# A change to a kernel

A Trainium2 kernel in Tile for eight cores. Each change is traced through the code before it is run; then its result is given, and at the end why.

## The kernel

This version passes the check below.

~~~python
import concourse.bass as bass
from concourse import mybir
from concourse.libnrt import (
    PhysicalAddress,
    get_dma_mask_from_physical,
    logical_to_physical_core_id,
)
BF = mybir.dt.bfloat16
F32 = mybir.dt.float32
U32 = mybir.dt.uint32
ACT = mybir.ActivationFunctionType
ALU = mybir.AluOpType
AX = mybir.AxisListType
ET = mybir.EngineType
MESH = ("core_a", "core_b", "hbm")
def input_shard_spec():
    return {"x": (MESH, None, None), "ctx_768": (MESH, None, None)}
def run(tasks):
    now, done, ready = 0.0, {}, {}
    live = list(tasks)
    while live:
        best = None
        for i, (name, gen, deps) in enumerate(live):
            if any(d not in done for d in deps):
                continue
            r = max([ready.get(name, 0.0)] + [done[d] for d in deps])
            key = (max(r, now), i)
            if best is None or key < best[0]:
                best = (key, i)
        (t, _), i = best
        name, gen, deps = live[i]
        try:
            pe, lat = next(gen)
            now = t + pe
            ready[name] = now + lat
        except StopIteration:
            done[name] = ready.get(name, now)
            live.pop(i)
def kernel(tc, ins, outs):
    nc = tc.nc
    x, ctx = ins["x"], ins["ctx_768"]
    out = outs[0]
    B, S, D, M, C, E, H = 4, 256, 256, 77, 192, 16, 128
    NT = 8
    RG = [list(range(8))]
    with (
        tc.sbuf_pool(name="const", bufs=1) as cp,
        tc.sbuf_pool(name="act", bufs=1) as ap_,
        tc.sbuf_pool(name="work", bufs=2) as wp,
    ):
        xs = ap_.tile([128, NT, D], BF, name="xs")
        ctxs = ap_.tile([M, B, C], BF, name="ctxs")
        recv = ap_.tile([128, 8, NT, D], BF, name="recv")
        ob = ap_.tile([128, NT, D], BF, name="ob")
        wq = cp.tile([128, 2, 512], BF, name="wq")
        wk = cp.tile([128, 2, 512], BF, name="wk")
        wv = cp.tile([128, 2, 512], BF, name="wv")
        wo = cp.tile([128, 4, D], BF, name="wo")
        bo = cp.tile([128, D], BF, name="bo")
        gx = cp.tile([128, 1], BF, name="gx")
        gf = cp.tile([128, 1], BF, name="gf")
        wg = cp.tile([E, D], BF, name="wg")
        w1 = cp.tile([128, E, 2, 256], BF, name="w1")
        w2 = cp.tile([128, E, D], BF, name="w2")
        ws1 = cp.tile([128, 2, 512], BF, name="ws1")
        ws2 = cp.tile([128, 2, D], BF, name="ws2")
        xv = x.rearrange("b (t p) d -> p (b t) d", p=128)
        def load_x(b):
            nc.sync.dma_start(out=xs[:, 2 * b : 2 * b + 2, :], in_=xv[:, 2 * b : 2 * b + 2, :])
        def load_kv(eng, w, n):
            eng.dma_start(out=w[:, 0, :], in_=ins[n][0:128, :])
            eng.dma_start(out=w[0:64, 1, :], in_=ins[n][128:192, :])
        warm = cp.tile([128, 1], F32, name="warm")
        nc.vector.memset(warm[:], 0.0)
        load_x(0)
        nc.scalar.dma_start(out=ctxs[:], in_=ctx.rearrange("b m c -> m b c"))
        nc.scalar.activation(warm[:], warm[:], ACT.Exp)
        load_kv(nc.sync, wk, "L0_xattn_Wk")
        nc.scalar.dma_start(out=wq[:], in_=ins["L0_xattn_Wq"].rearrange("(k p) n -> p k n", p=128))
        for b in range(1, B):
            load_x(b)
        load_kv(nc.sync, wv, "L0_xattn_Wv")
        nc.gpsimd.dma_start(out=gx[:], in_=ins["g_xattn"][None, :].to_broadcast([128, 1]))
        nc.gpsimd.dma_start(out=gf[:], in_=ins["g_ffn"][None, :].to_broadcast([128, 1]))
        nc.gpsimd.dma_start(out=bo[:], in_=ins["L0_xattn_bout"][None, :].to_broadcast([128, D]))
        nc.sync.dma_start(out=wg[:], in_=ins["L0_ffn_Wg"][:, :])
        nc.sync.dma_start(out=wo[:], in_=ins["L0_xattn_Wout"].rearrange("(k p) n -> p k n", p=128))
        nc.sync.dma_start(out=ws1[:], in_=ins["L0_ffn_Ws1"].rearrange("(k p) n -> p k n", p=128))
        nc.sync.dma_start(out=ws2[:], in_=ins["L0_ffn_Ws2"].rearrange("(k p) n -> p k n", p=128))
        for q in range(4):
            es = slice(4 * q, 4 * q + 4)
            nc.sync.dma_start(out=w1[:, es], in_=ins["L0_ffn_W1"][es].rearrange("e (k p) n -> p e k n", p=128))
            nc.sync.dma_start(out=w2[:, es], in_=ins["L0_ffn_W2"][es].rearrange("e p n -> p e n"))
        xnT = ap_.tile([128, 2, NT * 128], BF, name="xnT")
        xn2T = ap_.tile([128, 2, NT * 128], BF, name="xn2T")
        ctxT = ap_.tile([128, 2, B * M], BF, name="ctxT")
        kT = ap_.tile([128, 4, B * M], BF, name="kT")
        vs = ap_.tile([M, B, 8, 65], BF, name="vs")
        cwb = ap_.tile([128, B, E, 256], BF, name="cwb")
        lg = ap_.tile([128, NT, E], F32, name="lg")
        mx = ap_.tile([128, NT, 8], F32, name="mx")
        mi = ap_.tile([128, NT, 8], U32, name="mi")
        negms = [ap_.tile([128, 2, 128], BF, name=f"negm{b}") for b in range(B)]
        qT = ap_.tile([128, 4, NT * 128], BF, name="qT")
        wgT = ap_.tile([128, 2, E], F32, name="wgT")
        cwT = ap_.tile([E, NT * 128], BF, name="cwT")
        ident = cp.tile([128, 128], BF, name="ident")
        identf = cp.tile([128, 128], F32, name="identf")
        sel = cp.tile([128, 4, M], BF, name="sel")
        bt = cp.tile([128, D], F32, name="bt")
        xb = ap_.tile([128, NT, D], F32, name="xb")
        mhalf = cp.tile([128, 2], F32, name="mhalf")
        iota = cp.tile([128, E], F32, name="iota")
        tgx = cp.tile([128, 1], F32, name="tgx")
        tgf = cp.tile([128, 1], F32, name="tgf")
        nc.vector.memset(ident[:], 1.0)
        nc.vector.memset(mhalf[:], -0.5)
        nc.gpsimd.affine_select(
            out=ident[:], in_=ident[:], pattern=[[-1, 128]], compare_op=ALU.is_equal,
            fill=0.0, base=0, channel_multiplier=1,
        )
        nc.vector.memset(sel[:], 1.0)
        for t in negms:
            nc.vector.memset(t[:], 0.0)
        nc.vector.memset(vs[:, :, :, 64:65], 1.0)
        def late_consts():
            for r in (slice(0, 64), slice(64, 128)):
                nc.gpsimd.affine_select(
                    out=sel[r], in_=sel[r], pattern=[[-1, 4], [0, M]], compare_op=ALU.is_equal,
                    fill=0.0, base=0, channel_multiplier=1,
                )
            nc.gpsimd.tensor_copy(identf[:], ident[:])
            nc.gpsimd.iota(iota[:], pattern=[[1, E]], base=0, channel_multiplier=0,
                           allow_small_or_imprecise_dtypes=True)
        dram = nc.dram_tensor("cw_scratch", [B, E, 256], BF)
        with (
            tc.collective(replica_groups=RG, shared_outs=[recv[:]], sems=B) as cc,
            tc.psum_pool(name="ps", bufs=1) as pp,
        ):
            def bank(shape, dt, name):
                return pp.tile(shape, dt, tag="mm", bufs=6, name=name)
            def stats(src, t0, n, tag):
                st = wp.tile([128, n, 6], F32, tag="st" + tag, bufs=4)
                mv = wp.tile([128, n, 2], F32, tag="mv" + tag, bufs=4)
                rs = wp.tile([128, n], F32, tag="rs" + tag, bufs=4)
                for i in range(n):
                    nc.vector.bn_stats(st[:, i, :], src[:, t0 + i, :])
                for i in range(n):
                    nc.vector.bn_aggr(mv[:, i, :], st[:, i, :])
                nc.vector.tensor_scalar(rs[:], mv[:, :, 1], 1e-5, None, ALU.add)
                nc.gpsimd.tensor_tensor(rs[:], rs[:], mhalf[:, 0:n], ALU.pow)
                return mv, rs
            def norm1(b):
                mv, rs = stats(xs, 2 * b, 2, "a")
                yield
                xn = wp.tile([128, 2, D], BF, tag="xn", bufs=4)
                for i in range(2):
                    nc.vector.tensor_scalar(xn[:, i, :], xs[:, 2 * b + i, :], mv[:, i, 0:1], rs[:, i : i + 1], ALU.subtract, ALU.mult)
                yield xn
            def context():
                for b in range(B):
                    tp = bank([128, 2, 128], BF, "tpc")
                    nc.tensor.transpose(tp[:, 0, 0:M], ctxs[:, b, 0:128], ident[0:M, 0:M])
                    nc.tensor.transpose(tp[0:64, 1, 0:M], ctxs[:, b, 128:192], ident[0:M, 0:M])
                    nc.scalar.copy(ctxT[:, 0, b * M : (b + 1) * M], tp[:, 0, 0:M])
                    nc.scalar.copy(ctxT[0:64, 1, b * M : (b + 1) * M], tp[0:64, 1, 0:M])
                yield 0.6, 0.6
                for c in range(4):
                    ps = bank([128, 512], F32, "psk")
                    nc.tensor.matmul(ps[:, 0 : B * M], lhsT=wk[:, 0, c * 128 : (c + 1) * 128], rhs=ctxT[:, 0, :], start=True, stop=False)
                    nc.tensor.matmul(ps[:, 0 : B * M], lhsT=wk[0:64, 1, c * 128 : (c + 1) * 128], rhs=ctxT[0:64, 1, :], start=False, stop=True)
                    nc.scalar.activation(kT[:, c, :], ps[:, 0 : B * M], ACT.Copy, scale=0.125)
                    yield 0.4, 0.0
            def values(b):
                ps = bank([128, 512], F32, "psv")
                nc.tensor.matmul(ps[0:M, :], lhsT=ctxT[:, 0, b * M : (b + 1) * M], rhs=wv[:, 0, :], start=True, stop=False)
                nc.tensor.matmul(ps[0:M, :], lhsT=ctxT[0:64, 1, b * M : (b + 1) * M], rhs=wv[0:64, 1, :], start=False, stop=True)
                nc.scalar.copy(vs[:, b, :, 0:64], ps[0:M, :].rearrange("p (h d) -> p h d", d=64))
            def gate_weights():
                tpg = bank([128, 2, 128], BF, "tpg")
                for k in range(2):
                    nc.tensor.transpose(tpg[:, k, 0:E], wg[:, k * 128 : (k + 1) * 128], ident[0:E, 0:E])
                nc.scalar.copy(wgT[:], tpg[:, :, 0:E])
            state = {}
            def scores(b, xn):
                tok = slice(b * 256, (b + 1) * 256)
                cm = slice(b * M, (b + 1) * M)
                tp = bank([128, 2, 256], BF, "tpx")
                for i in range(2):
                    for k in range(2):
                        nc.tensor.transpose(tp[:, k, i * 128 : (i + 1) * 128], xn[:, i, k * 128 : (k + 1) * 128], ident[:])
                nc.scalar.copy(xnT[:, :, tok], tp[:])
                yield 0.3, 0.9
                for c2 in range(2):
                    ps = bank([128, 2, 256], F32, "psq")
                    for j in range(2):
                        c = 2 * c2 + j
                        for k in range(2):
                            nc.tensor.matmul(ps[:, j, :], lhsT=wq[:, k, c * 128 : (c + 1) * 128], rhs=xnT[:, k, tok], start=(k == 0), stop=(k == 1))
                    (nc.scalar.copy, nc.vector.tensor_copy)[c2](qT[:, 2 * c2 : 2 * c2 + 2, tok], ps[:])
                    yield 0.5, 0.9 * c2
                negm = negms[b]
                for i in range(2):
                    tt = slice(b * 256 + i * 128, b * 256 + (i + 1) * 128)
                    pss = [bank([128, 512], F32, f"psd{hp}") for hp in range(2)]
                    for c in range(4):
                        for hp in range(2):
                            r = slice(64 * hp, 64 * hp + 64)
                            nc.tensor.matmul(pss[hp][:, c * M : (c + 1) * M], lhsT=qT[r, c, tt], rhs=kT[r, c, cm], start=True, stop=True)
                    for hp in range(2):
                        nc.vector.tensor_reduce(
                            negm[:, i, 64 * hp : 64 * hp + 4],
                            pss[hp][:, 0 : 4 * M].rearrange("p (c m) -> p c m", m=M),
                            axis=AX.X, op=ALU.max, negate=True,
                        )
                    yield 0.25, 1.3 * i
                tpm = bank([128, 2, 128], BF, "tpm")
                for i in range(2):
                    nc.tensor.transpose(tpm[:, i, :], negm[:, i, :], ident[:])
                nmT = wp.tile([128, 256], BF, tag="nmT", bufs=4)
                nc.vector.tensor_copy(nmT[:], tpm[:].rearrange("p a b -> p (a b)"))
                yield 0.1, 0.6
                pT = wp.tile([M, 2, 4, 256], BF, tag="pT", bufs=4)
                for c2 in range(2):
                    sts = [bank([128, 2, 256], F32, f"sT{hp}") for hp in range(2)]
                    for j in range(2):
                        c = 2 * c2 + j
                        for hp in range(2):
                            r = slice(64 * hp, 64 * hp + 64)
                            nc.tensor.matmul(sts[hp][0:M, j, :], lhsT=kT[r, c, cm], rhs=qT[r, c, tok], start=True, stop=False)
                        for hp in range(2):
                            r = slice(64 * hp, 64 * hp + 64)
                            nc.tensor.matmul(sts[hp][0:M, j, :], lhsT=sel[r, c, :], rhs=nmT[r, :], start=False, stop=True)
                    for hp in range(2):
                        nc.scalar.activation(pT[:, hp, 2 * c2 : 2 * c2 + 2, :], sts[hp][0:M], ACT.Exp)
                    yield 0.55, 1.2 * c2
                state[b] = pT
            def attend(b):
                tok = slice(b * 256, (b + 1) * 256)
                pT = state[b]
                oT = wp.tile([128, 4, 256], BF, tag="oT", bufs=4)
                ons = []
                for i in range(2):
                    it = slice(i * 128, (i + 1) * 128)
                    on = wp.tile([128, 4, 2, 64], BF, tag="on", bufs=4)
                    for hp in range(2):
                        po = bank([128, 4, 65], F32, f"po{hp}")
                        for c in range(4):
                            nc.tensor.matmul(po[:, c, :], lhsT=pT[:, hp, c, it], rhs=vs[:, b, 2 * c + hp, :], start=True, stop=True)
                        rc = wp.tile([128, 4, 1], F32, tag="rc", bufs=4)
                        nc.vector.reciprocal(rc[:], po[:, :, 64:65])
                        nc.vector.tensor_tensor(on[:, :, hp, :], po[:, :, 0:64], rc[:].to_broadcast([128, 4, 64]), ALU.mult)
                    ons.append(on)
                    yield 0.27, 1.2 * i
                for i in range(2):
                    it = slice(i * 128, (i + 1) * 128)
                    tpo = bank([128, 4, 128], BF, "tpo")
                    for c in range(4):
                        nc.tensor.transpose(tpo[:, c, :], ons[i][:, c, :, :].rearrange("p a d -> p (a d)"), ident[:])
                    nc.scalar.copy(oT[:, :, it], tpo[:])
                yield 0.5, 1.0
                ys = bank([128, 2, 256], F32, "psy")
                for i in range(2):
                    it = slice(i * 128, (i + 1) * 128)
                    for c in range(4):
                        nc.tensor.matmul(ys[:, i, :], lhsT=oT[:, c, it], rhs=wo[:, c, :], start=(c == 0), stop=(c == 3))
                    nc.vector.scalar_tensor_tensor(
                        xb[:, 2 * b + i, :], ys[:, i, :], tgx[:], xb[:, 2 * b + i, :], ALU.mult, ALU.add)
                mv, rs = stats(xb, 2 * b, 2, "b")
                xn2 = wp.tile([128, 2, D], F32, tag="xn2", bufs=2)
                yield 1.0, 2.2
                for i in range(2):
                    nc.vector.tensor_scalar(xn2[:, i, :], xb[:, 2 * b + i, :], mv[:, i, 0:1], rs[:, i : i + 1], ALU.subtract, ALU.mult)
                yield 0.0, 0.8
                tp = bank([128, 2, 256], F32, "tpy")
                for i in range(2):
                    for k in range(2):
                        nc.tensor.transpose(tp[:, k, i * 128 : (i + 1) * 128], xn2[:, i, k * 128 : (k + 1) * 128], identf[:])
                xf = wp.tile([128, 2, 256], F32, tag="xf", bufs=2)
                nc.scalar.copy(xf[:], tp[:])
                nc.vector.tensor_copy(xn2T[:, :, tok], xf[:])
                yield 1.0, 0.8
                ps = bank([128, 2, E], F32, "psr")
                for i in range(2):
                    for k in range(2):
                        nc.tensor.matmul(ps[:, i, :], lhsT=xf[:, k, i * 128 : (i + 1) * 128], rhs=wgT[:, k, :], start=(k == 0), stop=(k == 1))
                t2 = slice(2 * b, 2 * b + 2)
                bc = [128, 2, E]
                nc.vector.tensor_copy(lg[:, t2, :], ps[:])
                for i in range(2 * b, 2 * b + 2):
                    nc.vector.max(mx[:, i, :], lg[:, i, :])
                    nc.vector.max_index(mi[:, i, :], mx[:, i, :], lg[:, i, :])
                mf = wp.tile([128, 2, 2], F32, tag="mf")
                ex = wp.tile(bc, F32, tag="ex")
                e1 = wp.tile(bc, F32, tag="e1")
                sm = wp.tile([128, 2, 1], F32, tag="sm")
                m0 = wp.tile(bc, F32, tag="m0")
                m1 = wp.tile(bc, F32, tag="m1")
                cw = wp.tile(bc, BF, tag="cw")
                nc.vector.tensor_tensor(ex[:], lg[:, t2, :], mx[:, t2, 0:1].to_broadcast(bc), ALU.subtract)
                nc.scalar.activation(ex[:], ex[:], ACT.Tanh, scale=0.5)
                nc.vector.tensor_copy(mf[:], mi[:, t2, 0:2])
                io = iota[:, None, :].to_broadcast(bc)
                nc.vector.tensor_tensor(m0[:], io, mf[:, :, 0:1].to_broadcast(bc), ALU.is_equal)
                nc.vector.tensor_tensor(m1[:], io, mf[:, :, 1:2].to_broadcast(bc), ALU.is_equal)
                nc.vector.tensor_tensor(m0[:], m0[:], m1[:], ALU.add)
                nc.vector.tensor_scalar(e1[:], ex[:], -1.0, 1.0, ALU.mult, ALU.add)
                nc.vector.reciprocal(e1[:], e1[:])
                nc.vector.scalar_tensor_tensor(ex[:], ex[:], 1.0, e1[:], ALU.add, ALU.mult)
                nc.vector.tensor_reduce(sm[:], ex[:], axis=AX.X, op=ALU.add)
                nc.vector.reciprocal(sm[:], sm[:])
                nc.vector.tensor_tensor(m0[:], m0[:], sm[:].to_broadcast(bc), ALU.mult)
                nc.vector.tensor_tensor(cw[:], ex[:], m0[:], ALU.mult)
                yield 0.1, 3.0
                tpw = bank([128, 2, 128], BF, "tpw")
                for i in range(2):
                    nc.tensor.transpose(tpw[0:E, i, :], cw[:, i, :], ident[:])
                nc.vector.tensor_copy(cwT[:, tok], tpw[0:E].rearrange("p a b -> p (a b)"))
                nc.sync.dma_start(out=dram[b], in_=cwT[:, tok])
                for q in range(2):
                    nc.sync.dma_start(
                        out=cwb[:, b, 8 * q : 8 * q + 8, :],
                        in_=dram[b, 8 * q : 8 * q + 8][None].to_broadcast([128, 8, 256]),
                    )
                yield 0.1, 0.0
            zs = {}
            def moe(b):
                tk = slice(b * 256, (b + 1) * 256)
                z = pp.tile([128, 2, D], F32, tag="z", bufs=2, name="z")
                zs[b] = z
                pend = None
                def down(last):
                    hh, wds = pend
                    for j in range(2):
                        for i in range(2):
                            nc.tensor.matmul(
                                z[:, i, :], lhsT=hh[:, j, i * 128 : (i + 1) * 128], rhs=wds[j],
                                start=(u == 1 and j == 0 and i == 0), stop=(last and j == 1), skip_group_check=True,
                            )
                for u in range(9):
                    es = [E, E + 1] if u == 0 else [2 * u - 2, 2 * u - 1]
                    pg = bank([128, 2, 256], F32, "g")
                    pu = bank([128, 2, 256], F32, "u")
                    wds = []
                    for ps, off in ((pg, 1), (pu, 0)):
                        for j, e in enumerate(es):
                            for k in range(2):
                                if e < E:
                                    w = w1[:, e, k, off * 128 : off * 128 + 128]
                                else:
                                    w = ws1[:, k, off * 256 + j * 128 : off * 256 + j * 128 + 128]
                                nc.tensor.matmul(ps[:, j, :], lhsT=w, rhs=xn2T[:, k, tk], start=(k == 0), stop=(k == 1))
                    wds = [w2[:, e, :] if e < E else ws2[:, j, :] for j, e in enumerate(es)]
                    sg = wp.tile([128, 2, 256], BF, tag="sg", bufs=4)
                    hh = wp.tile([128, 2, 256], BF, tag="hh", bufs=4)
                    nc.scalar.activation(sg[:], pg[:], ACT.Silu)
                    if u > 0:
                        sc = wp.tile([128, 2, 256], BF, tag="sc", bufs=4)
                        nc.vector.tensor_tensor(sc[:], sg[:], cwb[:, b, es[0] : es[0] + 2, :], ALU.mult)
                        nc.vector.tensor_tensor(hh[:], pu[:], sc[:], ALU.mult)
                        down(False)
                    else:
                        nc.vector.tensor_tensor(hh[:], pu[:], sg[:], ALU.mult)
                    pend = (hh, wds)
                    yield 1.6, (3.0 if u == 0 else 0.0)
                u = 9
                down(True)
                yield 0.5, 0.0
                finish(b)
                yield 0.0, 0.0
            ov = out.rearrange("(r b) (t p) d -> r p (b t) d", r=8, p=128)
            def finish(n):
                ts = slice(2 * n, 2 * n + 2)
                z = zs[n]
                for i in range(2):
                    nc.vector.scalar_tensor_tensor(
                        ob[:, 2 * n + i, :], z[:, i, :], tgf[:], xb[:, 2 * n + i, :], ALU.mult, ALU.add)
                for arm in tc.SwitchCoreId([ET.Pool, ET.SP], n=128):
                    me = arm.logical % 8
                    base = arm.logical - me
                    if me == 0:
                        if n == 0:
                            cc.wait_entry_barrier(synchronizes=[recv[:]])
                        total = 0
                        for r in range(1, 8):
                            src = logical_to_physical_core_id(base + r, arm.node_id_4, trn_type="TRN2")
                            total += bin(get_dma_mask_from_physical(src, arm.pa.phys)).count("1")
                        cc.wait_inc(cc.sems[n], total, acquire=[recv[:, :, ts, :]])
                        nc.sync.dma_start(out=ov[0, :, ts, :], in_=ob[:, ts, :])
                        for r in range(1, 8):
                            nc.sync.dma_start(out=ov[r, :, ts, :], in_=recv[:, r, ts, :])
                    else:
                        dst = logical_to_physical_core_id(base, arm.node_id_4, trn_type="TRN2")
                        pa = PhysicalAddress.from_phys(dst, node_id=arm.node_id_4)
                        cc.remote_dma(
                            recv[:, me, ts, :].rearrange("p t d -> p (t d)"),
                            ob[:, ts, :].rearrange("p t d -> p (t d)"),
                            remote_sem=cc.sems[n],
                            pid=pa.pnc, routing_id=pa.rid,
                            dma_engine_mask=get_dma_mask_from_physical(arm.pa.phys, dst),
                        )
            gens = [norm1(b) for b in range(B)]
            next(gens[0])
            late_consts()
            xns = [None] * B
            for b in range(1, B):
                next(gens[b])
                xns[b - 1] = next(gens[b - 1])
            xns[B - 1] = next(gens[B - 1])
            nc.scalar.activation(tgx[:], gx[:], ACT.Tanh)
            nc.scalar.activation(tgf[:], gf[:], ACT.Tanh)
            nc.gpsimd.tensor_scalar(bt[:], bo[:], tgx[:], None, ALU.mult)
            for t in range(NT):
                nc.gpsimd.tensor_tensor(xb[:, t, :], xs[:, t, :], bt[:], ALU.add)
            def simple(f, *a):
                f(*a)
                yield 0.5, 0.0
            tasks = [["ctx", context(), []]]
            for b in range(B):
                tasks.append([f"s{b}", scores(b, xns[b]), ["ctx"] if b == 0 else []])
            for b in range(B):
                tasks.append([f"v{b}", simple(values, b), ["ctx", f"s{b}"] if b == 0 else ["ctx"]])
            tasks.append(["g", simple(gate_weights), ["v3"]])
            for b in range(B):
                tasks.append([f"a{b}", attend(b), [f"s{b}", f"v{b}"]])
            for b in range(B):
                tasks.append([f"m{b}", moe(b), ["s3", f"a{b}"] + ([f"m{b-1}"] if b else [])])
            run(tasks)
~~~

## The check

Each version is built for the chip and then run in the instruction-level simulator with its race detector on. The run must end, and the outputs must be finite and agree with the reference within bounds. A version can fail by a data race, a semaphore race, a deadlock, NaN or inf, wrong values, a read of memory that it has not written, or a refusal by the build. The simulator fills memory that was never written with NaN and refuses most reads of bytes that still belong to an earlier tile. Tile gives a tile its slot at its first write; tiles of one tag take their slots in the order in which the code first writes them, while other ready work may be reordered; a deadlock over slots is found when the kernel is built. The race detector takes semaphore waits and drains, with what follows from them, as order. Queue order serves between TensorE's matmuls and transposes, except in the row-tile case below; on another engine it does not order a compute instruction's write after an earlier compute instruction's read, whatever the distance. It also counts as data races, when nothing orders them, two engines on one PSUM bank and 32-partition quadrant, reads included; two matmuls from different row tiles of one tiling mode into one bank and quadrant; and two Pool instructions in which different Q7 cores both read or both write the same 16 partitions, the cores being counted from each operand's start partition. A wait on an engine's compute instruction covers its earlier compute instructions. Most reads of SBUF or PSUM bytes last written under another tensor's name are refused, padding included.

## Change 1, to the kernel above

~~~diff
--- before.py
+++ after.py
@@ -15,27 +15,38 @@
 MESH = ("core_a", "core_b", "hbm")
 def input_shard_spec():
     return {"x": (MESH, None, None), "ctx_768": (MESH, None, None)}
-def run(tasks):
-    now, done, ready = 0.0, {}, {}
+SEM = 0.12
+def run(tasks, t0, banks):
+    free = {e: t0 for e in "PAVGD"}
+    ring = [t0] * banks
+    done, ready = {}, {}
     live = list(tasks)
     while live:
         best = None
-        for i, (name, gen, deps) in enumerate(live):
+        for i, (name, gen, deps, prio) in enumerate(live):
             if any(d not in done for d in deps):
                 continue
-            r = max([ready.get(name, 0.0)] + [done[d] for d in deps])
-            key = (max(r, now), i)
+            r = max([ready.get(name, 0.0), free["P"]] + [done[d] for d in deps])
+            key = r + prio
             if best is None or key < best[0]:
-                best = (key, i)
-        (t, _), i = best
-        name, gen, deps = live[i]
+                best = (key, i, r)
+        _, i, t = best
+        name, gen, deps, prio = live[i]
         try:
-            pe, lat = next(gen)
-            now = t + pe
-            ready[name] = now + lat
+            nb, chain = next(gen)
         except StopIteration:
-            done[name] = ready.get(name, now)
+            done[name] = t if name not in ready else ready[name]
             live.pop(i)
+            continue
+        for k in range(nb):
+            t = max(t, ring[k])
+        for eng, cost in chain:
+            t = max(t, free[eng]) + cost
+            free[eng] = t
+            t += SEM
+        ready[name] = t
+        if nb:
+            ring = sorted(ring[nb:] + [t] * nb)
 def kernel(tc, ins, outs):
     nc = tc.nc
     x, ctx = ins["x"], ins["ctx_768"]
@@ -80,9 +91,9 @@
         for b in range(1, B):
             load_x(b)
         load_kv(nc.sync, wv, "L0_xattn_Wv")
-        nc.gpsimd.dma_start(out=gx[:], in_=ins["g_xattn"][None, :].to_broadcast([128, 1]))
-        nc.gpsimd.dma_start(out=gf[:], in_=ins["g_ffn"][None, :].to_broadcast([128, 1]))
-        nc.gpsimd.dma_start(out=bo[:], in_=ins["L0_xattn_bout"][None, :].to_broadcast([128, D]))
+        nc.sync.dma_start(out=gx[:], in_=ins["g_xattn"][None, :].to_broadcast([128, 1]))
+        nc.sync.dma_start(out=gf[:], in_=ins["g_ffn"][None, :].to_broadcast([128, 1]))
+        nc.sync.dma_start(out=bo[:], in_=ins["L0_xattn_bout"][None, :].to_broadcast([128, D]))
         nc.sync.dma_start(out=wg[:], in_=ins["L0_ffn_Wg"][:, :])
         nc.sync.dma_start(out=wo[:], in_=ins["L0_xattn_Wout"].rearrange("(k p) n -> p k n", p=128))
         nc.sync.dma_start(out=ws1[:], in_=ins["L0_ffn_Ws1"].rearrange("(k p) n -> p k n", p=128))
@@ -164,13 +175,13 @@
                     nc.tensor.transpose(tp[0:64, 1, 0:M], ctxs[:, b, 128:192], ident[0:M, 0:M])
                     nc.scalar.copy(ctxT[:, 0, b * M : (b + 1) * M], tp[:, 0, 0:M])
                     nc.scalar.copy(ctxT[0:64, 1, b * M : (b + 1) * M], tp[0:64, 1, 0:M])
-                yield 0.6, 0.6
+                yield 4, [("P", 0.7), ("A", 1.0)]
                 for c in range(4):
                     ps = bank([128, 512], F32, "psk")
                     nc.tensor.matmul(ps[:, 0 : B * M], lhsT=wk[:, 0, c * 128 : (c + 1) * 128], rhs=ctxT[:, 0, :], start=True, stop=False)
                     nc.tensor.matmul(ps[:, 0 : B * M], lhsT=wk[0:64, 1, c * 128 : (c + 1) * 128], rhs=ctxT[0:64, 1, :], start=False, stop=True)
                     nc.scalar.activation(kT[:, c, :], ps[:, 0 : B * M], ACT.Copy, scale=0.125)
-                    yield 0.4, 0.0
+                    yield 1, [("P", 0.4), ("A", 0.31)]
             def values(b):
                 ps = bank([128, 512], F32, "psv")
                 nc.tensor.matmul(ps[0:M, :], lhsT=ctxT[:, 0, b * M : (b + 1) * M], rhs=wv[:, 0, :], start=True, stop=False)
@@ -182,15 +193,16 @@
                     nc.tensor.transpose(tpg[:, k, 0:E], wg[:, k * 128 : (k + 1) * 128], ident[0:E, 0:E])
                 nc.scalar.copy(wgT[:], tpg[:, :, 0:E])
             state = {}
-            def scores(b, xn):
+            def scores(b):
                 tok = slice(b * 256, (b + 1) * 256)
                 cm = slice(b * M, (b + 1) * M)
+                xn = xns[b]
                 tp = bank([128, 2, 256], BF, "tpx")
                 for i in range(2):
                     for k in range(2):
                         nc.tensor.transpose(tp[:, k, i * 128 : (i + 1) * 128], xn[:, i, k * 128 : (k + 1) * 128], ident[:])
                 nc.scalar.copy(xnT[:, :, tok], tp[:])
-                yield 0.3, 0.9
+                yield 1, [("P", 0.3), ("A", 0.48)]
                 for c2 in range(2):
                     ps = bank([128, 2, 256], F32, "psq")
                     for j in range(2):
@@ -198,7 +210,7 @@
                         for k in range(2):
                             nc.tensor.matmul(ps[:, j, :], lhsT=wq[:, k, c * 128 : (c + 1) * 128], rhs=xnT[:, k, tok], start=(k == 0), stop=(k == 1))
                     (nc.scalar.copy, nc.vector.tensor_copy)[c2](qT[:, 2 * c2 : 2 * c2 + 2, tok], ps[:])
-                    yield 0.5, 0.9 * c2
+                    yield 1, [("P", 0.6), ("AV"[c2], 0.55)]
                 negm = negms[b]
                 for i in range(2):
                     tt = slice(b * 256 + i * 128, b * 256 + (i + 1) * 128)
@@ -213,13 +225,13 @@
                             pss[hp][:, 0 : 4 * M].rearrange("p (c m) -> p c m", m=M),
                             axis=AX.X, op=ALU.max, negate=True,
                         )
-                    yield 0.25, 1.3 * i
+                    yield 2, [("P", 0.25), ("V", 0.78)]
                 tpm = bank([128, 2, 128], BF, "tpm")
                 for i in range(2):
                     nc.tensor.transpose(tpm[:, i, :], negm[:, i, :], ident[:])
                 nmT = wp.tile([128, 256], BF, tag="nmT", bufs=4)
                 nc.vector.tensor_copy(nmT[:], tpm[:].rearrange("p a b -> p (a b)"))
-                yield 0.1, 0.6
+                yield 1, [("P", 0.15), ("V", 0.2)]
                 pT = wp.tile([M, 2, 4, 256], BF, tag="pT", bufs=4)
                 for c2 in range(2):
                     sts = [bank([128, 2, 256], F32, f"sT{hp}") for hp in range(2)]
@@ -233,7 +245,7 @@
                             nc.tensor.matmul(sts[hp][0:M, j, :], lhsT=sel[r, c, :], rhs=nmT[r, :], start=False, stop=True)
                     for hp in range(2):
                         nc.scalar.activation(pT[:, hp, 2 * c2 : 2 * c2 + 2, :], sts[hp][0:M], ACT.Exp)
-                    yield 0.55, 1.2 * c2
+                    yield 2, [("P", 0.55), ("A", 0.96)]
                 state[b] = pT
             def attend(b):
                 tok = slice(b * 256, (b + 1) * 256)
@@ -251,14 +263,14 @@
                         nc.vector.reciprocal(rc[:], po[:, :, 64:65])
                         nc.vector.tensor_tensor(on[:, :, hp, :], po[:, :, 0:64], rc[:].to_broadcast([128, 4, 64]), ALU.mult)
                     ons.append(on)
-                    yield 0.27, 1.2 * i
+                    yield 2, [("P", 0.27), ("V", 0.86)]
                 for i in range(2):
                     it = slice(i * 128, (i + 1) * 128)
                     tpo = bank([128, 4, 128], BF, "tpo")
                     for c in range(4):
                         nc.tensor.transpose(tpo[:, c, :], ons[i][:, c, :, :].rearrange("p a d -> p (a d)"), ident[:])
                     nc.scalar.copy(oT[:, :, it], tpo[:])
-                yield 0.5, 1.0
+                yield 2, [("P", 0.55), ("A", 0.96)]
                 ys = bank([128, 2, 256], F32, "psy")
                 for i in range(2):
                     it = slice(i * 128, (i + 1) * 128)
@@ -268,10 +280,10 @@
                         xb[:, 2 * b + i, :], ys[:, i, :], tgx[:], xb[:, 2 * b + i, :], ALU.mult, ALU.add)
                 mv, rs = stats(xb, 2 * b, 2, "b")
                 xn2 = wp.tile([128, 2, D], F32, tag="xn2", bufs=2)
-                yield 1.0, 2.2
+                yield 1, [("P", 1.0), ("V", 1.8), ("G", 0.7)]
                 for i in range(2):
                     nc.vector.tensor_scalar(xn2[:, i, :], xb[:, 2 * b + i, :], mv[:, i, 0:1], rs[:, i : i + 1], ALU.subtract, ALU.mult)
-                yield 0.0, 0.8
+                yield 0, [("V", 0.65)]
                 tp = bank([128, 2, 256], F32, "tpy")
                 for i in range(2):
                     for k in range(2):
@@ -279,7 +291,7 @@
                 xf = wp.tile([128, 2, 256], F32, tag="xf", bufs=2)
                 nc.scalar.copy(xf[:], tp[:])
                 nc.vector.tensor_copy(xn2T[:, :, tok], xf[:])
-                yield 1.0, 0.8
+                yield 1, [("P", 1.0), ("A", 0.48), ("V", 0.34)]
                 ps = bank([128, 2, E], F32, "psr")
                 for i in range(2):
                     for k in range(2):
@@ -311,7 +323,7 @@
                 nc.vector.reciprocal(sm[:], sm[:])
                 nc.vector.tensor_tensor(m0[:], m0[:], sm[:].to_broadcast(bc), ALU.mult)
                 nc.vector.tensor_tensor(cw[:], ex[:], m0[:], ALU.mult)
-                yield 0.1, 3.0
+                yield 1, [("P", 0.3), ("V", 0.6), ("A", 0.15), ("V", 1.3)]
                 tpw = bank([128, 2, 128], BF, "tpw")
                 for i in range(2):
                     nc.tensor.transpose(tpw[0:E, i, :], cw[:, i, :], ident[:])
@@ -322,7 +334,7 @@
                         out=cwb[:, b, 8 * q : 8 * q + 8, :],
                         in_=dram[b, 8 * q : 8 * q + 8][None].to_broadcast([128, 8, 256]),
                     )
-                yield 0.1, 0.0
+                yield 1, [("P", 0.15), ("V", 0.2), ("D", 5.5)]
             zs = {}
             def moe(b):
                 tk = slice(b * 256, (b + 1) * 256)
@@ -341,7 +353,8 @@
                     es = [E, E + 1] if u == 0 else [2 * u - 2, 2 * u - 1]
                     pg = bank([128, 2, 256], F32, "g")
                     pu = bank([128, 2, 256], F32, "u")
-                    wds = []
+                    sg = wp.tile([128, 2, 256], BF, tag="sg", bufs=4)
+                    hh = wp.tile([128, 2, 256], BF, tag="hh", bufs=4)
                     for ps, off in ((pg, 1), (pu, 0)):
                         for j, e in enumerate(es):
                             for k in range(2):
@@ -350,24 +363,26 @@
                                 else:
                                     w = ws1[:, k, off * 256 + j * 128 : off * 256 + j * 128 + 128]
                                 nc.tensor.matmul(ps[:, j, :], lhsT=w, rhs=xn2T[:, k, tk], start=(k == 0), stop=(k == 1))
+                        if off == 1:
+                            nc.scalar.activation(sg[:], pg[:], ACT.Silu)
                     wds = [w2[:, e, :] if e < E else ws2[:, j, :] for j, e in enumerate(es)]
-                    sg = wp.tile([128, 2, 256], BF, tag="sg", bufs=4)
-                    hh = wp.tile([128, 2, 256], BF, tag="hh", bufs=4)
-                    nc.scalar.activation(sg[:], pg[:], ACT.Silu)
                     if u > 0:
                         sc = wp.tile([128, 2, 256], BF, tag="sc", bufs=4)
                         nc.vector.tensor_tensor(sc[:], sg[:], cwb[:, b, es[0] : es[0] + 2, :], ALU.mult)
                         nc.vector.tensor_tensor(hh[:], pu[:], sc[:], ALU.mult)
+                        yield 2, [("P", 1.05)]
                         down(False)
+                        yield 0, [("P", 0.52)]
                     else:
                         nc.vector.tensor_tensor(hh[:], pu[:], sg[:], ALU.mult)
+                        yield 2, [("P", 1.05)]
                     pend = (hh, wds)
-                    yield 1.6, (3.0 if u == 0 else 0.0)
                 u = 9
+                yield 0, [("V", 1.0)]
                 down(True)
-                yield 0.5, 0.0
+                yield 0, [("P", 0.5)]
                 finish(b)
-                yield 0.0, 0.0
+                yield 0, [("V", 0.8)]
             ov = out.rearrange("(r b) (t p) d -> r p (b t) d", r=8, p=128)
             def finish(n):
                 ts = slice(2 * n, 2 * n + 2)
@@ -399,30 +414,37 @@
                             pid=pa.pnc, routing_id=pa.rid,
                             dma_engine_mask=get_dma_mask_from_physical(arm.pa.phys, dst),
                         )
-            gens = [norm1(b) for b in range(B)]
-            next(gens[0])
-            late_consts()
+            def norms(b):
+                g = norm1(b)
+                next(g)
+                yield 0, [("V", 0.9), ("G", 0.7)]
+                xns[b] = next(g)
+                yield 0, [("V", 0.52)]
             xns = [None] * B
-            for b in range(1, B):
-                next(gens[b])
-                xns[b - 1] = next(gens[b - 1])
-            xns[B - 1] = next(gens[B - 1])
-            nc.scalar.activation(tgx[:], gx[:], ACT.Tanh)
-            nc.scalar.activation(tgf[:], gf[:], ACT.Tanh)
-            nc.gpsimd.tensor_scalar(bt[:], bo[:], tgx[:], None, ALU.mult)
-            for t in range(NT):
-                nc.gpsimd.tensor_tensor(xb[:, t, :], xs[:, t, :], bt[:], ALU.add)
+            for _ in norms(0):
+                pass
+            def gates():
+                nc.scalar.activation(tgx[:], gx[:], ACT.Tanh)
+                nc.scalar.activation(tgf[:], gf[:], ACT.Tanh)
+                nc.gpsimd.tensor_scalar(bt[:], bo[:], tgx[:], None, ALU.mult)
+                for t in range(NT):
+                    nc.gpsimd.tensor_tensor(xb[:, t, :], xs[:, t, :], bt[:], ALU.add)
+                yield 0, [("A", 0.2), ("G", 6.0)]
             def simple(f, *a):
                 f(*a)
-                yield 0.5, 0.0
-            tasks = [["ctx", context(), []]]
+                yield 1, [("P", 0.5), ("A", 0.48)]
+            tasks = [["ctx", context(), [], 0.0], ["n0", iter(()), [], 0.0]]
+            for b in range(1, B):
+                tasks.append([f"n{b}", norms(b), [f"n{b-1}"], 0.0])
+            tasks.append(["gates", gates(), ["ctx", "n3"], 0.0])
             for b in range(B):
-                tasks.append([f"s{b}", scores(b, xns[b]), ["ctx"] if b == 0 else []])
+                tasks.append([f"s{b}", scores(b), [f"n{b}"] + (["ctx"] if b == 0 else []), 0.3 * b])
             for b in range(B):
-                tasks.append([f"v{b}", simple(values, b), ["ctx", f"s{b}"] if b == 0 else ["ctx"]])
-            tasks.append(["g", simple(gate_weights), ["v3"]])
+                tasks.append([f"v{b}", simple(values, b), ["ctx"], 0.5 + 0.3 * b])
+            tasks.append(["g", simple(gate_weights), ["v3"], 2.0])
             for b in range(B):
-                tasks.append([f"a{b}", attend(b), [f"s{b}", f"v{b}"]])
+                tasks.append([f"a{b}", attend(b), [f"s{b}", f"v{b}", "gates", "g"], 0.3 * b])
             for b in range(B):
-                tasks.append([f"m{b}", moe(b), ["s3", f"a{b}"] + ([f"m{b-1}"] if b else [])])
-            run(tasks)
+                tasks.append([f"m{b}", moe(b), ["s3", f"a{b}"] + ([f"m{b-1}"] if b else []), 1.5])
+            late_consts()
+            run(tasks, 13.0, 6)
~~~

### Trace

1. Hunks in order.
 - `run` is rewritten: it simulates P/A/V/G/D clocks and a ring of 6 banks, and picks the least `r + prio`. It touches emission order only.
 - The loads of `gx`, `gf` and `bo` move from the Pool queue to `nc.sync`.
 - All `yield` values become `(nb, chain)`.
 - `scores(b)` reads `xns[b]` when first run.
 - `moe`: `sg` and `hh` are declared earlier, Silu is issued between the gate and up matmuls, and yields stand around `down`.
 - `norms` and `gates` become tasks, and `late_consts()` runs just before `run`.
 - Shapes, tags, `bufs` and the semaphores in `finish` are unchanged.

2. Do the three moved loads cast? The Trainium skill's DMA page makes a casting DMA Pool-only. `gx`, `gf` and `bo` are BF, like `wq` and `xs`, which SP and ACT already load into BF. Their values feed F32 arithmetic, so a BF declaration points to BF inputs. The source broadcasts along step 0, and the skill allows a source to repeat. No printed line shows a cast.

3. Python form. Every generator given to `run` yields a pair; `norms` wraps `norm1`, whose bare yields never reach `run`. `n0` is `iter(())`, so `done["n0"] = t`, as `ready` lacks it. `ring[k]` needs at most k = 3 of 6. All dependency names exist. This closes.

4. Emission order of producers. Does anything read a tile before its write is emitted? Attends wait on `gates` (`tgx`, `xb`) and `g` (`wgT`). `sel`, `identf` and `iota` come from `late_consts()` before `run`. `xns[b]` is set before `n{b}` ends. The open place is `s1`, which depends on `n1` but not on `ctx`, yet reads `kT`.

5. By hand from 13.0. `ctx` step 1: P to 13.7, ready 14.94. `n1`: V to 14.6, ready 15.54. `ctx` c0 at 14.94, then `n1`'s second step, c1 at 15.89. `n1` ends, and `n2` starts at 16.29. `s1` tpx goes at 16.29 (key 16.59), c2 at 16.84, `s1` psq0 at 17.32, c3 at 17.92. Only then does `s1` do psq1 (18.71) and psd (key 21.23). All four `kT` writes are emitted first, so the suspicion closes on this schedule, which is deterministic.

6. Slots: `on` has `bufs=4`, two per attend, and both are read only in the tpo step. If four attends wrote their first `on` before any second, every second would have to wait for a slot. The model now makes i=0 cost latency, so interleaving is real. The start of the attends is needed.

7. Continuing: `n3` is done at 21.57; `gates` runs then, ready 28.04. Scores and values keep P busy: `s1` done 29.24, `s0` 30.75, `v3` emitted at 33.87, `s2` done 38.19. `g` has priority 2.0 and is emitted at 39.40, ready 41.08. `s3`'s last step is at 40.60, ready 42.35. `g` retires on key 43.15, before `s3` on 43.25. So T = 41.15 (P free) starts `a0`, `a1` and `a2` together; `a3` still lacks `s3`.

8. The attends:
 - `a0` i0: key 41.15, V to 42.40, ready 42.52.
 - `a1` i0: key 41.72, V to 43.26, ready 43.38.
 - `a2` i0: key 42.29 against `a0` 42.52; V to 44.12, ready 44.24.
 - `a0` i1: key 42.62, V to 44.98, ready 45.10.
 The four `on` slots hold a0i0, a1i0, a2i0 and a0i1. `a0` is complete, so that four-way wait does not arise.
 - `a1` i1: key 43.68, the fifth `on`, which must await `a0`'s tpo.
 - `s3` retires at key 44.55; `a3` i0 has key 44.55 against `a2` 44.84, and takes the sixth `on`.

9. Those two steps hold PSUM: `po` banks are released only after the tensor_tensor into `on`, which awaits a slot. Two blocked pairs hold 4 of 6 "mm" banks. `a0`'s tpo needs two. Does `a2` i1 come first and take the last two? That would lock. After a3i0 (t = 44.24 by the ring) P is free at 44.51, so `a2` has key 45.11. `a0` has T + 0.39 + 4×0.86 + 0.12 = 45.10. `a0` goes first by 0.01, and the sum depends on T on both sides (T+3.95 against T+3.96). The tpo gets the last two banks, its transposes depend only on finished work, and both of `a0`'s `on` slots come free for numbers 5 and 6. `rc` has four buffers and exactly four pending tiles. The build has an order without a cycle.

10. Next: `a2` i1 (key 46.25) precedes `a1` tpo (key 46.53), as the seventh `on`, holding two banks. `a1`'s two `on` tiles already have slots, so its tpo takes two free banks and releases two slots: one for `a2` i1, one for `a3` i1. This closes.

11. `xn2` and `xf`, two buffers each. Writes of `xn2`: `a0` about 51.2, `a1` 53.0, then `a0`'s tpy at 53.7 releases the first before `a2`'s write (key 57.8). `a0`'s psr is emitted at 57.2, before `a2`'s tpy, so the third `xf` finds a slot. `cw`: even if `a2`'s psr precedes `a0`'s tpw, its psr bank is freed by the `lg` copy without waiting for `cw`, so tpw gets a bank. `oT`, `nmT`, `pT`, `xn` and the stats tags have four for four batches.

12. `moe`. Is `pend` still the previous unit? For u=0 there is no `down`, and `pend = (hh, wds)` follows the yield. For u=1 `down(False)` uses unit 0, with `start` on i=0, j=0 alone. That one start clears the bank's bits, per the skill's PSUM page, so i=1 overwrites first. For u=8 `down` uses unit 7; then u=9, `down(True)` uses unit 8. `u` belongs to the one generator and survives yields. `hh` has four slots with at most two live. `m{b}` follows `m{b-1}`, so `z` with two buffers is enough.

13. Silu between the groups reads `pg` while TensorE writes `pu`: these are separate "mm" tiles, hence separate banks. Both tiles are read before the first yield. `sg` is written by Silu and only then read by DVE. No collision.

14. Pool order: the second norm step of batch 0 is DVE work, so `late_consts` moving behind it adds no Pool neighbour. Later `rs` pow instructions and `gates` work on full 128-partition operands starting at partition 0, so cores keep their own partitions. `xb` is written by `gates` before any attend updates it, and Tile orders the crossing of engines.

15. `finish` still runs in order 0..3 through the `m` dependencies, with the entry barrier at n = 0 and one semaphore per batch. Core 0's wait depends only on the other cores' sends, which do not wait on core 0 past the entry barrier. No cycle.

16. Weighing: nothing changes arithmetic. The riskiest place is `on` against the six banks, where the order `a0` tpo (45.10) before `a2` i1 (45.11) leaves exactly two banks; the line `key = r + prio` with those costs closes it narrowly. The remaining doubt is a slip in the hand schedule, which would give a build-time slot deadlock. The forecast is a pass.

Verdict before the run: it passes the check (chance of passing: 80 in 100).

### Result

The version passed the check.

## Why change 1 passed

A near version read memory that it had not written, or went out of bounds:

~~~text
concourse.bass_interp.WorkerFailure: Worker process crashed during simulation: 1 (exit code 1), 2 (exit code 1), 3 (exit code 1), 4 (exit code 1), 5 (exit code 1), 6 (exit code 1), 7 (exit code 1), 8 (exit code 1)
Worker 1 raised RuntimeError: Attempt to read data for sbuf tensor wgT_161 (id: 37) accessed memory that's uninitialized
(The other workers' errors are in this exception's `raised`, and on stderr.)
~~~

From that version to this one:

~~~diff
--- before.py
+++ after.py
@@ -444,5 +444,5 @@
             tasks.append(["g", simple(gate_weights), ["v3"], 2.0])
             for b in range(B):
-                tasks.append([f"a{b}", attend(b), [f"s{b}", f"v{b}", "gates"] + (["g"] if b == 0 else []), 0.3 * b])
+                tasks.append([f"a{b}", attend(b), [f"s{b}", f"v{b}", "gates", "g"], 0.3 * b])
             for b in range(B):
                 tasks.append([f"m{b}", moe(b), ["s3", f"a{b}"] + ([f"m{b-1}"] if b else []), 1.5])
~~~

What the near version broke is emission order. In this version `run` chooses the order from costs and priorities, and a reader emitted before its writer has no producer for Tile to order it after; this rests on the message and the code.

`gate_weights` alone fills `wgT` (`nc.scalar.copy(wgT[:], tpg[:, :, 0:E])`). Its task `g` waits for `v3` and carries priority 2.0, so it is emitted late. Each attend reads `wgT` in the `psr` matmuls (`rhs=wgT[:, k, :]`).

The line that holds is `[f"s{b}", f"v{b}", "gates", "g"]`, given to all four attends. The near version gave `g` to batch 0 only, so `a1` to `a3` could start once their own scores, their own values and `gates` were done. Its message names the result: a read of `wgT_161`, uninitialized. The batch is not named; likely it was `a1`, because in the trace's schedule `s1` retires near 29, well before `s2` and `s3`, and the priority of 2.0 lets the steps of a started attend go ahead of `g`.

In the older kernel, `run` gave no such priority: `g` stood before the attends in the list, which broke ties.

The same kind of gap remains at `kT`: only `s0` waits for `ctx`. There no dependency protects `s1`; the costs do, since all four `kT` writes are emitted before its `psd` step.

On a chip. No chip run of this version is shown, and a pass in the simulator leaves that open.

The trace in hindsight. Step 4 decided it: attends wait on `g` for `wgT`, exactly the line whose narrower form failed in the near version. It closed this in a clause, without asking what a narrower list would do; step 7 then held `a0`, `a1` and `a2` for `g`, as the printed line does. No step that the verdict rests on was found false. Step 1 overstates that all `yield` values become `(nb, chain)`: `norm1` keeps `yield` and `yield xn`, and step 3 allows for that, though it calls both bare. Recounted from the printed costs, step 5 holds (c3 at 17.92, `psd` key 21.23), and so do steps 8 to 10 relative to T (45.10 against 45.11, then `a2` i1 at 46.25 against `a1` tpo at 46.26, which is itself picked at 46.53). T = 41.15 in step 7 and the times in step 11 hold as well, except that `a2`'s `xn2` write, whose key is 57.77 when `a0`'s `psr` is picked, is itself picked at 58.07; the order is the same. The pass settles the `on` and bank doubt for this build. The final step ranked that doubt as riskiest; the near version's run points instead to `wgT`. Step 2 rests on unprinted input dtypes, which the pass supports.

To carry over. When a list scheduler decides emission order from modelled costs, check for every task that reads a shared tile that its own dependency list, not just the first batch's, contains the task that writes it, directly or through a task in that list; where it does not, run the schedule by hand, as for `kT` here.
